# A change to a kernel

A Trainium2 kernel in raw Bass. Each change is traced through the code before it is run; then its result is given, and at the end why.

## The inputs

From the reference program:

~~~python
kernel_name = 'mk_flamingo_gated_d2_seqx_r8_a1b2dc'
~~~

The reference program's inputs, by name, type and shape:

~~~text
x: float32 [16, 128, 256]
ctx_2048: float32 [16, 128, 256]
mask_BxSxS2_ff0: float32 [16, 128, 128]
g_xattn: float32 [2]
g_ffn: float32 [2]
L0_xattn_theta_w: float32 [64, 128]
L0_xattn_theta_b: float32 [64]
L0_xattn_phi_w: float32 [64, 128]
L0_xattn_phi_b: float32 [64]
L0_xattn_g_w: float32 [64, 128]
L0_xattn_g_b: float32 [64]
L0_xattn_ln_gamma: float32 [64, 256]
L0_xattn_ln_beta: float32 [64, 256]
L0_xattn_out_w: float32 [128, 64]
L0_xattn_out_b: float32 [128]
L0_ffn_Wr: float32 [16, 256]
L0_ffn_bias: float32 [16]
L0_ffn_Wg: float32 [16, 256, 128]
L0_ffn_Wu: float32 [16, 256, 128]
L0_ffn_Wd: float32 [16, 128, 256]
L0_ffn_sWg: float32 [256, 128]
L0_ffn_sWu: float32 [256, 128]
L0_ffn_sWd: float32 [128, 256]
L1_xattn_Wq: float32 [256, 256]
L1_xattn_bq: float32 [256]
L1_xattn_Wk: float32 [256, 256]
L1_xattn_bk: float32 [256]
L1_xattn_Wv: float32 [256, 256]
L1_xattn_bv: float32 [256]
L1_ffn_gate_w: float32 [16, 256]
L1_ffn_expert_gate_up: float32 [16, 352, 256]
L1_ffn_expert_down: float32 [16, 256, 176]
L1_ffn_shared_gate_up: float32 [1408, 256]
L1_ffn_shared_down: float32 [256, 704]
L1_ffn_shared_gate_vec: float32 [1, 256]
~~~

## The kernel

This version passes the check below. Parts that the changes do not touch are left out, as marked.

~~~python
from contextlib import ExitStack
import concourse.bass as bass
from concourse import mybir
F32 = mybir.dt.float32
F32R = mybir.dt.float32r
ALU = mybir.AluOpType
ACT = mybir.ActivationFunctionType
AX_X = mybir.AxisListType.X
P = 128
NB, D = 16, 256
DC = D // P
LAT = 64
BLK = 512
NBLK = NB * P // BLK
PER = BLK // P
NE = 16
NCW = NE + 1
NL = NCW + 1
NSENT = 8
GRAIN = 16
WGU, WD = 2 * DC * P, D
WT = WGU + WD
TILES = (17, 28)
TOPK = (2, 4)
TOPK_EPS = 1e-9
LN_EPS = 1e-5
EXPERT = (P, 176)
SLOTS = 4
def gated_blocks(nc, x_in, ctx_in, mask_in, gates_in, ident_in,
                 lat_w, lat_b, lat_out_w, lat_out_b, lat_norm,
                 qkv_w, qk_b, v_b, router_w, router_b, ffn_w, out):
    with ExitStack() as ctx:
        def sb(name, shape, dt=F32):
            return ctx.enter_context(nc.sbuf_tensor(name, shape, dt))
# ... lines 35 to 38 left out
        xn = xn_comb[:, :].rearrange("p (b d) -> p b d", b=NB)
        comb = xn_comb[:, :].rearrange("p (b j n) -> p b j n", b=NBLK, j=2)
# ... lines 41 to 46 left out
        ident = sb("ident", [P, P])
        tg = sb("tg", [P, 4])
        mhalf = sb("mhalf", [P, NB])
        ones = sb("ones", [LAT, LAT])
        bn6 = sb("bn6", [P, NB, 6])
        mv = sb("mv", [P, NB, 2])
        ve = sb("ve", [P, NB])
        rstd = sb("rstd", [P, NB])
        lw = sb("lw", [P, 3, LAT])
        lb = sb("lb", [LAT, 3])
        low = sb("low", [LAT, P])
        lob = sb("lob", [P, 1])
        lnorm = sb("lnorm", [LAT, 2, D])
# ... lines 60 to 76 left out
        QT = [part(DC * BLK).rearrange("p (c n) -> p c n", c=DC) for _ in range(2)]
        KT = [part(DC * BLK).rearrange("p (c n) -> p c n", c=DC) for _ in range(2)]
# ... lines 79 to 88 left out
        mu = sb("mu", [LAT, 4, 1])
# ... lines 90 to 116 left out
        cw_rows = [nc.dram_tensor("cw_rows0", (NCW, NB * P), F32, kind="Internal").ap(),
# ... lines 118 to 126 left out
        bank = [ctx.enter_context(nc.psum_tensor(f"bank{i}", [P, BLK], F32)) for i in range(6)]
        pair_bank = ctx.enter_context(nc.psum_tensor("pair_bank", [P, DC, BLK], F32))
        bank += [pair_bank[:, c, :] for c in range(DC)]
        x_in_ok = [sem(f"x_in_ok{g}") for g in range(NBLK)]
        small_ok, later_ok, out_ok = sem("small_ok"), sem("later_ok"), sem("out_ok")
        ctx_ok = [sem(f"ctx_ok{g}") for g in range(NBLK)]
        tanh_ok, const_ok, rw_hi_ok, rw_lo_ok = sem("tanh_ok"), sem("const_ok"), sem("rw_hi_ok"), sem("rw_lo_ok")
        qkv_hi_ok, qkv_lo_ok = sem("qkv_hi_ok"), sem("qkv_lo_ok")
        N_SMALL = 9
        names = ("stats", "aggr", "var", "rstd", "xn", "xTp", "hi", "lo")
        norm = [dict(zip(names, (sem(f"norm{n}_{s}") for s in names))) for n in range(4)]
        names = ("logits", "z", "centred", "exp", "step", "cw", "cwT", "turned", "stored")
        rout = [dict(zip(names, (sem(f"router{n}_{s}") for s in names))) for n in range(2)]
        names = ("w_hi", "w_lo", "g", "u", "silu", "gu", "h", "h_hi", "h_lo", "down", "summed",
                 "turned", "x")
        ffn = [dict(zip(names, (sem(f"ffn{n}_{s}") for s in names))) for n in range(2)]
        raw_ok = [[sem(f"raw{n}_ok{s}") for s in range(SLOTS)] for n in range(2)]
        comb_ok = [[sem(f"comb{n}_ok{b}") for b in range(NBLK)] for n in range(2)]
        names = ("thph", "thph_sb", "g_sb", "sc", "max", "exp", "rec", "pT", "pT_sb", "txT", "txT_sb", "tx",
                 "tx_sb", "st", "ag", "means", "mu", "d", "q", "var", "rstd", "u", "v", "h", "w", "ctx", "res", "x")
        a0 = dict(zip(names, (sem(f"lat_{s}") for s in names)))
        names = ("vb", "proj", "proj_sb", "v", "v_sb", "sc", "sm", "max", "exp", "rec", "rt", "pT", "pT_sb", "o",
                 "res", "x")
        a1 = dict(zip(names, (sem(f"att_{s}") for s in names)))
        block = ctx.enter_context(nc.Block())
        def rounds_of(layer):
            n = TILES[layer] // SLOTS
            assert TILES[layer] - SLOTS * n <= 1
            return (n, TILES[layer] - SLOTS * n)
        def pair_done(round_, slot):
            return (round_ * 2 + slot // 2 - 1) * 2 * NBLK
        def run(steps, *stages):
            for i in range(steps):
                for lag, stage in stages:
                    if 0 <= i - lag < NB:
                        stage(i - lag)
# ... lines 163 to 168 stand in the diff
        A_SPLIT, A_FFN = 14, 19
        LOAD, NORM, LATENTS, SCORES, TURN_P, WEIGH, TURN_TX, MEAN, VAR, OUT = 0, 1, 2, 3, 4, 5, 6, 7, 8, 9
        STATS, XN, TURN_X, LOGITS, TURN_CW = 9, 10, 11, 12, 14
        B_STEPS = NB + 17
        B_SPLIT, B_FFN = 17, 22
        B_SUMS, B_XN, B_TURN, B_PROJ, B_SCORES, B_TURN_P, B_OUT = 0, 1, 2, 3, 10, 11, 12
        B_XN3, B_TURN3, B_LOGITS, B_TURN_CW = 13, 14, 15, 17
        EARLY = A_STEPS - A_FFN
        assert EARLY == B_STEPS - B_FFN and EARLY % 2 == 1
        A_THPH, A_G, A_SCORES, A_P, A_TX, A_TURNTX, A_MEANS, A_OUT = 0, 2, 6, 7, 1, 3, 4, 5
        B_SUM, B_ROWS, B_PROJECT, B_V, B_SC, B_P, B_O = 0, 2, 6, 1, 3, 4, 5
        LOGITS_BANK, CW_BANK = (A_MEANS, B_P), (A_TURNTX, B_P)
# ... lines 181 to 183 left out
        def _(sp):
            for g in range(NBLK):
                sp.dma_start(x[:, PER * g:PER * g + PER, :],
                             x_in[PER * g:PER * g + PER].rearrange("b p d -> p b d")).then_inc(x_in_ok[g], 16)
                if g == 0:
# ... lines 189 to 191 left out
                    for src, dst in small:
                        sp.dma_start(dst[:], src).then_inc(small_ok, 16)
                sp.dma_start(ctx_sb[:, PER * g:PER * g + PER, :],
                             ctx_in[PER * g:PER * g + PER].rearrange("b p d -> p b d")).then_inc(ctx_ok[g], 16)
            for src, dst in [(qkv_w, qkv_raw[:]), (qk_b, qkb[:]), (v_b, vb[:]),
                             (mask_in.rearrange("b p k -> p b k"), mask[:])]:
                sp.dma_start(dst, src).then_inc(later_ok, 16)
# ... lines 199 to 204 left out
            def load_comb(layer, t, blk, j):
                cols = slice(blk * BLK, blk * BLK + BLK)
                if layer == 0:
                    src = cw_rows[0][t, cols].unsqueeze(0).to_broadcast([P, BLK])
                    sp.dma_start(comb[:, blk, j, :], src).then_inc(comb_ok[0][blk], 16)
                else:
                    src = cw_rows[1].rearrange("(t g) n -> t g n", g=P // GRAIN)[t][:, cols]
# ... lines 212 to 235 left out
            for layer in range(2):
# ... lines 237 to 249 left out
                def body(i, last):
                    for q in range(2):
                        for b in range(NBLK):
# ... lines 253 to 258 left out
                            if more:
                                sp.wait_ge(f["h"], i * 4 * NBLK + (q * NBLK + b) * 2 + 2)
# ... lines 261 to 265 left out
            for k in range(NB):
                sp.wait_ge(ffn[1]["x"], k + 1)
# ... lines 268 to 270 left out
        def _(pool):
            pool.memset(mhalf[:], -0.5).then_inc(const_ok, 1)
            pool.memset(ones[:], 1.0 / LAT).then_inc(const_ok, 1)
            pool.memset(probs[:], -1.0).then_inc(const_ok, 1)
            pool.wait_ge(const_ok, 3)
            pool.wait_ge(small_ok, 16 * N_SMALL)
            pool.wait_ge(tanh_ok, 1)
            def row_rstd(n):
                def stage(b):
                    pool.wait_ge(norm[n]["var"], b + 1)
# ... lines 281 to 286 stand in the diff
                pool.wait_ge(a0["thph"], b + 1)
                pool.tensor_scalar(ctx_sb[:, b, :], ctx_sb[:, b, :], lob[:, 0:1], tg[:, 0:1], ALU.add, ALU.mult)\
                    .then_inc(a0["ctx"], 1)
                pool.wait_ge(a0["ctx"], b + 1)
                pool.tensor_tensor(x[:, b, :], x[:, b, :], ctx_sb[:, b, :], ALU.add).then_inc(a0["res"], 1)
            def lat_rstd(b):
# ... lines 293 to 306 stand in the diff
            act.activation(tg[:], tg[:], ACT.Tanh).then_inc(tanh_ok, 1)
            act.activation(rw_hi[:], rw_raw[:], ACT.Copy).then_inc(rw_hi_ok, 1)
            def split_rows(n, src):
                def stage(k):
                    act.wait_ge(norm[n]["xTp"], k + 1)
                    act.activation(xT_hi[:, :, k * P:k * P + P],
                                   bank[src][:, 0:D].rearrange("p (c n) -> p c n", c=DC),
                                   ACT.Copy).then_inc(norm[n]["hi"], 1)
                return stage
            def router_exp(layer):
                def stage(b):
                    if last_of_block(b):
                        g, s = b // PER, rout[layer]
                        act.wait_ge(s["centred"], g + 1)
                        act.activation(ez[:], z[:, :, 0:NE], ACT.Exp).then_inc(s["exp"], 1)
                        if layer == 1:
                            act.activation(es[:], z[:, :, NE], ACT.Exp, scale=-1.0).then_inc(s["exp"], 1)
                return stage
            def router_out(layer):
                def stage(b):
                    if last_of_block(b):
                        g, s = b // PER, rout[layer]
                        act.wait_ge(s["cwT"], g + 1)
                        if g >= 2:
                            act.wait_ge(s["stored"], (16, 32)[layer] * (g - 1))
                        act.activation(cwT[:, g % 2, :], bank[CW_BANK[layer]][0:NCW, :], ACT.Copy).then_inc(s["turned"], 1)
# ... lines 333 to 353 left out
            def early_split(layer):
                def stage(t):
                    if t < SLOTS:
                        split_tile(layer, t, 0, None)
                return stage
# ... lines 359 to 361 left out
            def early(part, layer):
                def stage(k):
                    if k < EARLY - 1:
                        part(layer, k, k % 2, k < 2)
                return stage
# ... lines 367 to 405 left out
            def experts(layer):
                n_round, left = rounds_of(layer)
                for k in range(EARLY - 1, FIRST):
                    hidden(layer, k, k % 2)
                    if k >= FIRST - 2:
                        split_tile(layer, k % 2, 1, FIRST - 2)
                def body(i, last):
                    for q in range(2):
                        for m in range(2 * NBLK):
                            hidden(layer, i * FIRST + q * 2 * NBLK + m, m % 2)
                            if m in (3, 5):
                                slot = (2 * q + 2 + (m == 5)) % SLOTS
                                r = i if q == 0 else i + 1
                                if q == 0 or not last or slot < left:
                                    split_tile(layer, slot, r, pair_done(r, slot))
                with act.Fori(1, n_round - 1) as i:
                    body(i, False)
                body(n_round - 1, True)
                for m in range(left * NBLK):
                    hidden(layer, n_round * 4 * NBLK + m, m % 2)
# ... lines 426 to 440 left out
            def exp1(b):
# ... lines 442 to 446 left out
                act.activation(pr[b % 2], sm[b % 2], ACT.Exp, bias=nmx1[:, b % 2, :],
                               accum_out=rs1[:, b % 4, :]).then_inc(a1["exp"], 1)
# ... lines 449 to 459 left out
        def _(dve):
            dve.wait_ge(small_ok, 16 * N_SMALL)
            dve.wait_ge(rw_hi_ok, 1)
            dve.tensor_tensor(rw_lo[:], rw_raw[:], rw_hi[:].bitcast(F32), ALU.subtract).then_inc(rw_lo_ok, 1)
            dve.wait_ge(tanh_ok, 1)
            dve.wait_ge(const_ok, 3)
            def row_stats(n, ready):
                def stage(b):
# ... lines 468 to 477 stand in the diff
                    s = norm[n]
                    dve.wait_ge(s["rstd"], b + 1)
                    dve.tensor_scalar(xn[:, b, :], x[:, b, :], mv[:, b, 0:1], rstd[:, b:b + 1],
                                      ALU.subtract, ALU.mult).then_inc(s["xn"], 1)
                return stage
            def split_rows(n, src):
                def stage(k):
                    dve.wait_ge(norm[n]["hi"], k + 1)
                    dst = slice(k * P, k * P + P)
# ... lines 487 to 501 stand in the diff
                    g = b // PER
                    dve.wait_ge(s["logits"], g + 1)
                    if g >= 1:
                        dve.wait_ge(s["exp"], (1 + layer) * g)
                    lg = bank[LOGITS_BANK[layer]][:, 128:128 + PER * NL].rearrange("p (b e) -> p b e", b=PER)
                    if layer == 0:
                        ins = dve.tensor_tensor(z[:, :, 0:NE], lg[:, :, 0:NE],
                                                rb[:].unsqueeze(1).to_broadcast([P, PER, NE]), ALU.add)
                    else:
                        ins = dve.tensor_copy(z[:], lg[:, :, 0:NCW])
                    ins.then_inc(s["z"], 1)
                    dve.wait_ge(s["z"], g + 1)
# ... lines 514 to 523 stand in the diff
                    step(dve.memset(top8[:, :, TOPK[layer]:8], -1.0))
                    for k in range(PER):
                        last = dve.match_replace(rest[:, k, :], top8[:, k, :], probs[:, k, :], 0.0)
                    step(last)
                    step(dve.tensor_tensor(rest[:, :, 0:NE], probs[:, :, 0:NE], rest[:, :, 0:NE], ALU.subtract))
                    step(dve.tensor_reduce(rowst[:], rest[:, :, 0:NE], AX_X, ALU.add))
                    if layer == 0:
                        step(dve.tensor_scalar(rowst[:], rowst[:], TOPK_EPS, None, ALU.add))
                    step(dve.reciprocal(rowrc[:], rowst[:]))
                    if g >= 1:
                        dve.wait_ge(s["cwT"], g)
                    if layer == 0:
                        dve.memset(cw[:, :, NE:NCW], 1.0)
                    else:
                        step(dve.tensor_scalar(es[:], es[:], 1.0, None, ALU.add))
                        dve.reciprocal(cw[:, :, NE], es[:])
                    dve.tensor_tensor(cw[:, :, 0:NE], rest[:, :, 0:NE], wide(rowrc[:]), ALU.mult)\
                        .then_inc(s["cw"], 1)
                return stage
            def split_tile(layer, t, slot):
                f = ffn[layer]
                dve.wait_ge(f["w_hi"], t + 1)
                dve.tensor_tensor(w_lo[:, slot, :], w_raw[:, slot, :], w_hi[:, slot, :].bitcast(F32),
                                  ALU.subtract).then_inc(f["w_lo"], 1)
            def add_sum(layer, downs, blk, opens=False):
# ... lines 549 to 551 left out
                if opens:
                    if blk == 0 and layer == 0:
                        dve.wait_ge(a0["res"], NB)
                    elif blk == 0:
                        dve.wait_ge(ffn[0]["turned"], NB)
                    dve.tensor_copy(dst, pair_bank[:]).then_inc(f["summed"], 1)
                    return
                dve.tensor_tensor(dst, pair_bank[:], dst, ALU.add).then_inc(f["summed"], 1)
            def hidden(layer, n, par, first, comb_at, comb_count):
# ... lines 561 to 565 left out
                dve.tensor_tensor(gu[:], sg[:, par, :], bank[2 + ffn_bank(n, par)][:, :], ALU.mult).then_inc(f["gu"], 1)
# ... lines 567 to 572 left out
            def hidden_low(layer, n, par):
                f = ffn[layer]
                dve.wait_ge(f["h_hi"], n + 1)
                dve.tensor_tensor(h_lo[:, par, :], hh[:, par, :], h_hi[:, par, :].bitcast(F32),
                                  ALU.subtract).then_inc(f["h_lo"], 1)
            def first_hidden(layer, k):
                blk, slot, opening = first_round(k)
                hidden(layer, k, k % 2, k < 2, (blk, k % 2), 32 if opening else 64)
            def first_sum_and_low(layer, k):
                if k >= 2 and k % 2 == 0:
# ... lines 583 to 588 stand in the diff
                        split_tile(layer, t, t)
                return stage
            def early(part, layer):
                def stage(k):
                    if k < EARLY - 1:
                        part(layer, k)
                return stage
            def maxes(b):
                dve.wait_ge(a0["sc"], b + 1)
                if b >= 2:
                    dve.wait_ge(a0["exp"], 2 * (b - 1))
                dve.tensor_reduce(nmx[:, b % 2, :], bank[A_SCORES][:, :].rearrange("p (c s) -> p c s", c=2), AX_X,
                                  ALU.max, negate=True).then_inc(a0["max"], 1)
            def sums(b):
                dve.wait_ge(a0["exp"], 2 * (b + 1))
                dve.reciprocal(rr[:, b % 2, :], rs[:, b % 4, :]).then_inc(a0["rec"], 1)
            def weigh_out(b):
# ... lines 606 to 609 left out
                dve.tensor_tensor(txT[b % 2].rearrange("p (c l) -> p c l", c=2),
                                  bank[A_TX][:, 0:2 * LAT].rearrange("p (c l) -> p c l", c=2),
                                  rr[:, b % 2, :].unsqueeze(2).to_broadcast([P, 2, LAT]), ALU.mult)\
                    .then_inc(a0["txT_sb"], 1)
# ... lines 614 to 619 stand in the diff
                dve.bn_aggr(txmv[:, b % 2, :], tx6[:, b % 2, :]).then_inc(a0["ag"], 1)
# ... lines 621 to 629 stand in the diff
                dve.scalar_tensor_tensor(q2[:, b % 2, :], dmu[:, b % 2, :], dmu[:, b % 2, :],
                                         txmv[:, b % 2, 1:2], ALU.mult, ALU.add).then_inc(a0["q"], 1)
            def tx_var(b):
                dve.wait_ge(a0["means"], b + 2)
                if b >= 2:
# ... lines 635 to 640 stand in the diff
                dve.wait_ge(a0["rstd"], b + 1)
                dve.wait_ge(a0["u"], b + 1)
                if b >= 2:
                    dve.wait_ge(a0["h"], b - 1)
                dve.scalar_tensor_tensor(hv[b % 2], hu[b % 2], hrstd[:, b % 2, :], lnorm[:, 1, :],
                                         ALU.mult, ALU.add).then_inc(a0["v"], 1)
            def lat_add(b):
                dve.wait_ge(a0["w"], b + 1)
# ... lines 649 to 660 stand in the diff
                    first_hidden(layer, k)
                    first_sum_and_low(layer, k)
                    if k >= FIRST - 2:
                        split_tile(layer, SLOTS + k % 2, k % 2)
# ... lines 665 to 675 stand in the diff
                                    split_tile(layer, i * SLOTS + slot, slot)
                                elif not last or slot < left:
                                    split_tile(layer, i * SLOTS + SLOTS + slot, slot)
                with dve.Fori(1, n_round - 1) as i:
                    body(i, False)
                body(n_round - 1, True)
                steps = n_round * 4 * NBLK
                for m in range(left * NBLK):
                    hidden(layer, steps + m, m % 2, False, (m, 0), n_round * 64 + 16)
# ... lines 685 to 697 stand in the diff
            dve.wait_ge(later_ok, 16 * 4)
            def masked(b):
                dve.wait_ge(a1["sc"], b + 1)
                if b >= 2:
# ... lines 702 to 707 stand in the diff
                dve.wait_ge(a1["exp"], b + 1)
                dve.reciprocal(rr1[:, b % 2, :], rs1[:, b % 4, :]).then_inc(a1["rec"], 1)
                dve.wait_ge(a1["rec"], b + 1)
                dve.tensor_scalar(rt1[:, b % 2, :], rr1[:, b % 2, :], tg[:, 1:2], None, ALU.mult)\
                    .then_inc(a1["rt"], 1)
            def att_add(b):
                dve.wait_ge(a1["rt"], b + 1)
                dve.wait_ge(a1["o"], b + 1)
                dve.wait_ge(a1["res"], b + 1)
# ... lines 717 to 730 stand in the diff
            def mm3(dst, w, xv, start=True, stop=True):
                pe.matmul(dst, w[0], xv[0], start=start, stop=False)
                pe.matmul(dst, w[0], xv[1], start=False, stop=False)
                return pe.matmul(dst, w[1], xv[0], start=False, stop=stop)
            def mm3c(dst, ws, xs):
                for c in range(len(ws)):
                    last = mm3(dst, ws[c], xs[c], start=c == 0, stop=c == len(ws) - 1)
                return last
            def xT(c, a, b):
                return (xT_hi[:, c, a:b], xT_lo[:, c, a:b])
            def turn_rows(n, dst, bank_free):
                def stage(k):
                    s = norm[n]
                    pe.wait_ge(s["xn"], k + 1)
                    if k >= 1:
                        pe.wait_ge(s["lo"], k)
                    bank_free(k)
                    for c in range(DC):
                        last = pe.transpose(bank[dst][:, c * P:c * P + P], xn[:, k, c * P:c * P + P], ident[:])
                    last.then_inc(s["xTp"], 1)
                return stage
            def turn_sums(layer, k, dst):
                for c in range(DC):
                    last = pe.transpose(bank[dst][:, c * P:c * P + P], accT[:, c, k * P:k * P + P], ident[:])
                last.then_inc(ffn[layer]["turned"], 1)
            def logits(layer, bank_free):
                def stage(b):
                    if not last_of_block(b):
                        return
                    s = rout[layer]
                    pe.wait_ge(norm[1 + 2 * layer]["lo"], b + 1)
                    bank_free(b)
                    for k in range(b - PER + 1, b + 1):
                        o = 128 + k % PER * NL
                        last = mm3c(bank[LOGITS_BANK[layer]][:, o:o + NL], [xT(c, k * P, k * P + P) for c in range(DC)],
                                    [(rw_hi[:, layer, c * NL:c * NL + NL], rw_lo[:, layer, c * NL:c * NL + NL])
                                     for c in range(DC)])
                    last.then_inc(s["logits"], 1)
                return stage
            def turn_weights(layer, bank_free):
                def stage(b):
                    if not last_of_block(b):
                        return
                    s = rout[layer]
                    pe.wait_ge(s["cw"], b // PER + 1)
                    bank_free(b)
                    for k in range(PER):
                        last = pe.transpose(bank[CW_BANK[layer]][0:NCW, k * P:k * P + P], cw[:, k, :], ident[:])
                    last.then_inc(s["cwT"], 1)
# ... lines 780 to 782 left out
            def gate_up(layer, n, blk, slot, par, first, tile):
# ... lines 784 to 787 left out
                early = isinstance(n, int) and n < EARLY
                if not first:
                    pe.wait_ge(f["silu"], n if early else n - 1)
                mm3c(bank[ffn_bank(n, par)][:, :], [(w_hi[:, slot, c * P:c * P + P], w_lo[:, slot, c * P:c * P + P])
                                       for c in range(DC)], x4).then_inc(f["g"], 1)
                if not first:
                    pe.wait_ge(f["gu"], n if early else n - 1)
# ... lines 795 to 797 left out
            def down(layer, n, slot, par, opens, closes, unit, first):
                f = ffn[layer]
                pe.wait_ge(f["h_lo"], n + 1)
                if opens and not first:
                    pe.wait_ge(f["summed"], unit)
                for c in range(DC):
                    a = WGU + c * P
                    last = mm3(pair_bank[:, c, :], (w_hi[:, slot, a:a + P], w_lo[:, slot, a:a + P]),
                               (h_hi[:, par, :], h_lo[:, par, :]), start=opens, stop=closes)
                last.then_inc(f["down"], 1)
            def first_gate_up(layer, k):
                blk, slot, _ = first_round(k)
# ... lines 810 to 815 stand in the diff
                        if k == 0:
                            banks_free()
                        first_gate_up(layer, k)
                        if k >= 1:
                            first_down(layer, k - 1)
                return stage
            def latents(b):
                pe.wait_ge(norm[0]["xn"], b + 1)
# ... lines 824 to 830 left out
                for c in range(2):
                    last = pe.matmul(bank[A_G][:, c * LAT:c * LAT + LAT], xn[:, b, c * P:c * P + P], lw[:, 2, :],
                                     start=True, stop=True)
                last.then_inc(a0["thph"], 1)
            def scores(b):
                pe.wait_ge(a0["thph_sb"], 2 * (b + 1))
                if b >= 1:
                    pe.wait_ge(a0["exp"], 2 * b)
                for c in range(2):
                    last = pe.matmul(bank[A_SCORES][:, c * D:c * D + D], thph[b % 2][:, 0, c * P:c * P + P],
                                     thph[b % 2][:, 1, :], start=True, stop=True)
                last.then_inc(a0["sc"], 1)
            def turn_p(b):
                pe.wait_ge(a0["exp"], 2 * (b + 1))
                if b >= 1:
                    pe.wait_ge(a0["pT_sb"], b)
                for j in range(2):
                    for c in range(2):
                        last = pe.transpose(bank[A_P][:, j * D + c * P:j * D + c * P + P],
                                            p_sb[b % 2][:, c, j * P:j * P + P], ident[:])
                last.then_inc(a0["pT"], 1)
            def weigh(b):
# ... lines 853 to 858 left out
                for c in range(2):
                    for j in range(2):
                        last = pe.matmul(bank[A_TX][:, c * LAT:c * LAT + LAT],
# ... lines 862 to 864 left out
            def turn_tx(b):
# ... lines 866 to 870 left out
                for c in range(2):
                    last = pe.transpose(bank[A_TURNTX][0:LAT, c * P:c * P + P], txT[b % 2][:, c * LAT:c * LAT + LAT],
                                        ident[:])
                last.then_inc(a0["tx"], 1)
            def means(b):
# ... lines 876 to 884 left out
                if b >= 1:
                    last = pe.matmul(bank[A_MEANS][0:LAT, 1:2], ones[:], q2[:, (b - 1) % 2, :], start=True, stop=True)
                if b < NB:
                    last = pe.matmul(bank[A_MEANS][0:LAT, 0:1], ones[:], txmv[:, b % 2, 0:1], start=True, stop=True)
# ... lines 889 to 906 left out
            def early_banks_free0():
                pe.wait_ge(a0["thph_sb"], 2 * NB)
                pe.wait_ge(a0["g_sb"], NB)
                pe.wait_ge(a0["exp"], 2 * NB)
# ... lines 911 to 915 left out
            def experts(layer):
                n_round, left = rounds_of(layer)
                for k in range(EARLY - 1, FIRST):
                    if k + 1 < FIRST:
                        first_gate_up(layer, k + 1)
                    else:
                        gate_up(layer, FIRST, 0, 0, 0, False, SLOTS)
                    first_down(layer, k)
                def body(i, last):
                    for k in range(FIRST):
                        n = i * FIRST + k
                        q, m = (k + 1) // (2 * NBLK), (k + 1) % (2 * NBLK)
                        if q < 2:
                            slot = 2 * q + m % 2
                            gate_up(layer, n + 1, m // 2, slot, m % 2, False,
                                    i * SLOTS + slot if m < 2 else None)
                        elif not last or left:
                            gate_up(layer, n + 1, 0, 0, 0, False, i * SLOTS + SLOTS)
# ... lines 934 to 939 stand in the diff
                for m in range(left * NBLK):
                    n = n_round * 4 * NBLK + m
                    if m + 1 < left * NBLK:
                        gate_up(layer, n + 1, m + 1, 0, (m + 1) % 2, False, None)
                    down(layer, n, 0, m % 2, True, True, n_round * 2 * NBLK + m, False)
                return n_round * 2 * NBLK + left * NBLK
            pe.wait_ge(norm[1]["lo"], NB)
            pe.wait_ge(rout[0]["turned"], NBLK)
            units = experts(0)
# ... lines 949 to 951 left out
            def sums_to_rows(k):
                pe.wait_ge(ffn[0]["summed"], units)
                if k >= 1:
                    pe.wait_ge(ffn[0]["x"], k)
                turn_sums(0, k, B_SUM)
            def project(b):
                B, j = b // PER, b % PER
                pe.wait_ge(norm[2]["lo"], PER * B + PER)
# ... lines 960 to 969 left out
            def scores1(b):
# ... lines 971 to 974 left out
                for c in range(DC):
                    last = pe.matmul(bank[B_SC][:, 0:P], QT[B % 2][:, c, o:o + P], KT[B % 2][:, c, o:o + P],
                                     start=c == 0, stop=c == DC - 1)
                last.then_inc(a1["sc"], 1)
            def turn_p1(b):
                step = b + B_TURN_P
# ... lines 981 to 985 left out
                if turned := blocks_before(step, B_TURN_CW):
                    pe.wait_ge(rout[1]["turned"], turned)
                pe.transpose(bank[B_P][:, 0:P], pr[b % 2], ident[:]).then_inc(a1["pT"], 1)
            def weigh1(b):
# ... lines 990 to 993 left out
                if (turned := b + B_OUT - B_TURN3) >= 1:
                    pe.wait_ge(norm[3]["lo"], turned)
                pe.matmul(bank[B_O][:, 0:D], prT[b % 2], V_sb[b % 4], start=True, stop=True).then_inc(a1["o"], 1)
            def logits1_bank_free(b):
                step = b + B_LOGITS
                pe.wait_ge(a1["pT_sb"], min(step - B_TURN_P + 1, NB))
                if turned := blocks_before(step, B_TURN_CW):
                    pe.wait_ge(rout[1]["turned"], turned)
            def weights1_bank_free(b):
                step = b + B_TURN_CW
                pe.wait_ge(a1["pT_sb"], min(step - B_TURN_P + 1, NB))
                pe.wait_ge(rout[1]["z"], blocks_before(step, B_LOGITS))
            pe.wait_ge(qkv_lo_ok, 1)
            def rows3_bank_free(k):
                pe.wait_ge(a1["x"], min(k + B_TURN3 - B_OUT + 1, NB))
            def early_banks_free1():
                pe.wait_ge(ffn[0]["x"], NB)
                pe.wait_ge(norm[2]["lo"], NB)
                pe.wait_ge(a1["proj_sb"], NB)
            run(B_STEPS, (B_OUT, weigh1), (B_SUMS, sums_to_rows), (B_SCORES, scores1), (B_TURN_P, turn_p1),
                (B_TURN, turn_rows(2, B_ROWS, lambda k: None)), (B_PROJ + PER - 1, project), (B_SCORES, values),
                (B_TURN3, turn_rows(3, B_O, rows3_bank_free)), (B_LOGITS, logits(1, logits1_bank_free)),
# ... lines 1016 to 1027 stand in the diff
        return w.reshape(n, P, DC, P).transpose(0, 3, 2, 1).reshape(n, P, DC * P)
    return np.ascontiguousarray(np.concatenate([turned(gate), turned(up), down.reshape(n, P, D)], axis=2))
def kernel(**inputs):
# ... lines 1031 to 1036 left out
    def wide(v):
        return c(np.broadcast_to(v.reshape(1, -1), (P, v.size)))
# ... lines 1039 to 1081 left out
~~~

## The check

Each version is built for the chip and then run in the instruction-level simulator with its race detector on. The run must end, and the outputs must be finite and agree with the reference within bounds. A version can fail by a data race, a semaphore race, a deadlock, NaN or inf, wrong values, a read of memory that it has not written, or a refusal by the build. The simulator fills memory that was never written with NaN and refuses most reads of bytes that still belong to an earlier tile.

## Change 1, to the kernel above

~~~diff
--- before.py
+++ after.py
@@ -163,6 +163,11 @@
         def last_of_block(b):
             return b % PER == PER - 1
         FIRST = SLOTS * NBLK
+        def final_batches(k):
+            a = 2 * (k - FIRST + 2 * NBLK - 2)
+            if k == FIRST:
+                return list(range(a, NB))
+            return list(range(a, a + 2)) if a >= 0 else []
         def first_round(k):
             return k // SLOTS, k % SLOTS, k % SLOTS < 2
         A_STEPS = NB + 14
@@ -281,6 +286,13 @@
                     pool.tensor_tensor(rstd[:, b:b + 1], ve[:, b:b + 1], mhalf[:, 0:1], ALU.pow)\
                         .then_inc(norm[n]["rstd"], 1)
                 return stage
+            def normalise(n):
+                def stage(b):
+                    s = norm[n]
+                    pool.wait_ge(s["rstd"], b + 1)
+                    pool.tensor_scalar(xn[:, b, :], x[:, b, :], mv[:, b, 0:1], rstd[:, b:b + 1],
+                                       ALU.subtract, ALU.mult).then_inc(s["xn"], 1)
+                return stage
             def add_context(b):
                 pool.wait_ge(norm[0]["xn"], b + 1)
                 pool.wait_ge(ctx_ok[b // PER], 16)
@@ -293,14 +305,15 @@
                 pool.wait_ge(a0["var"], b + 1)
                 pool.tensor_tensor(hrstd[:, b % 2, :], hve[:, b % 2, :], mhalf[0:LAT, 0:1], ALU.pow)\
                     .then_inc(a0["rstd"], 1)
-            run(A_STEPS, (VAR, lat_rstd), (STATS, row_rstd(1)), (LATENTS, add_context), (LOAD, row_rstd(0)))
+            run(A_STEPS, (VAR, lat_rstd), (STATS, row_rstd(1)), (NORM, normalise(0)), (LATENTS, add_context),
+                (LOAD, row_rstd(0)))
             pool.wait_ge(later_ok, 16 * 4)
             pool.tensor_scalar(vb[:], vb[:], tg[:, 1:2], None, ALU.mult).then_inc(a1["vb"], 1)
             pool.wait_ge(a1["vb"], 1)
             def add_v_bias(b):
                 pool.wait_ge(norm[2]["xn"], b + 1)
                 pool.tensor_tensor(x[:, b, :], x[:, b, :], vb[:], ALU.add).then_inc(a1["res"], 1)
-            run(B_STEPS, (B_SUMS, row_rstd(2)), (B_XN, add_v_bias), (B_OUT, row_rstd(3)))
+            run(B_STEPS, (B_XN, normalise(2)), (B_XN, add_v_bias), (B_SUMS, row_rstd(2)), (B_OUT, row_rstd(3)))
         @block.scalar
         def _(act):
             act.wait_ge(small_ok, 16 * N_SMALL)
@@ -468,10 +481,12 @@
                     s = norm[n]
                     ready(b)
                     dve.bn_stats(bn6[:, b, :], x[:, b, :]).then_inc(s["stats"], 1)
+                return stage
+            def row_aggregate(n):
+                def stage(b):
+                    s = norm[n]
                     dve.wait_ge(s["stats"], b + 1)
                     dve.bn_aggr(mv[:, b, :], bn6[:, b, :]).then_inc(s["aggr"], 1)
-                    dve.wait_ge(s["aggr"], b + 1)
-                    dve.tensor_scalar(ve[:, b:b + 1], mv[:, b, 1:2], LN_EPS, None, ALU.add).then_inc(s["var"], 1)
                 return stage
             def normalise(n):
                 def stage(b):
@@ -487,15 +502,24 @@
                     dve.tensor_tensor(xT_lo[:, :, dst], bank[src][:, 0:D].rearrange("p (c n) -> p c n", c=DC),
                                       xT_hi[:, :, dst].bitcast(F32), ALU.subtract).then_inc(norm[n]["lo"], 1)
                 return stage
-            def router(layer):
-                s = rout[layer]
+            def row_eps(n):
+                def stage(b):
+                    dve.wait_ge(norm[n]["aggr"], b + 1)
+                    dve.tensor_scalar(ve[:, b:b + 1], mv[:, b, 1:2], LN_EPS, None, ALU.add)\
+                        .then_inc(norm[n]["var"], 1)
+                return stage
+            def stepper(layer):
                 done = [0]
                 def step(ins):
                     done[0] += 1
-                    ins.then_inc(s["step"], 1)
-                    dve.wait_ge(s["step"], done[0])
-                def wide(v):
-                    return v.unsqueeze(2).to_broadcast([P, PER, NE])
+                    ins.then_inc(rout[layer]["step"], 1)
+                    dve.wait_ge(rout[layer]["step"], done[0])
+                return step
+            steps_of = [stepper(0), stepper(1)]
+            def wide(v):
+                return v.unsqueeze(2).to_broadcast([P, PER, NE])
+            def router_logits(layer):
+                s, step = rout[layer], steps_of[layer]
                 def stage(b):
                     if not last_of_block(b):
                         return
@@ -514,10 +538,23 @@
                     step(dve.tensor_reduce(rowst[:], z[:, :, 0:NE], AX_X, ALU.max))
                     dve.tensor_tensor(z[:, :, 0:NE], z[:, :, 0:NE], wide(rowst[:]), ALU.subtract)\
                         .then_inc(s["centred"], 1)
-                    dve.wait_ge(s["exp"], (1 + layer) * (g + 1))
+                return stage
+            def router_probs(layer):
+                s, step = rout[layer], steps_of[layer]
+                def stage(b):
+                    if not last_of_block(b):
+                        return
+                    dve.wait_ge(s["exp"], (1 + layer) * (b // PER + 1))
                     step(dve.tensor_reduce(rowst[:], ez[:], AX_X, ALU.add))
                     step(dve.reciprocal(rowrc[:], rowst[:]))
                     step(dve.tensor_tensor(probs[:, :, 0:NE], ez[:], wide(rowrc[:]), ALU.mult))
+                return stage
+            def router_top(layer):
+                s, step = rout[layer], steps_of[layer]
+                def stage(b):
+                    if not last_of_block(b):
+                        return
+                    g = b // PER
                     for k in range(PER):
                         last = dve.max(top8[:, k, :], probs[:, k, 0:NE])
                     step(last)
@@ -583,6 +620,13 @@
                     u = k // 2 - 1
                     add_sum(layer, k, u // 2, opens=u % 2 == 0)
                 hidden_low(layer, k, k % 2)
+            def add_ffn(layer, src):
+                def stage(k):
+                    f = ffn[layer]
+                    dve.wait_ge(f["turned"], k + 1)
+                    dve.scalar_tensor_tensor(x[:, k, :], bank[src(k)][:, 0:D], tg[:, 2 + layer:3 + layer],
+                                             x[:, k, :], ALU.mult, ALU.add).then_inc(f["x"], 1)
+                return stage
             def early_split(layer):
                 def stage(t):
                     if t < SLOTS:
@@ -614,6 +658,7 @@
             def tx_stats(b):
                 dve.wait_ge(a0["tx_sb"], b + 1)
                 dve.bn_stats(tx6[:, b % 2, :], tx[b % 4]).then_inc(a0["st"], 1)
+            def tx_aggregate(b):
                 dve.wait_ge(a0["st"], b + 1)
                 if b >= 2:
                     dve.wait_ge(a0["means"], b - 1)
@@ -621,9 +666,11 @@
             def tx_mean(b):
                 dve.wait_ge(a0["means"], b + 1)
                 dve.tensor_copy(mu[:, b % 4, :], bank[A_MEANS][0:LAT, 0:1]).then_inc(a0["mu"], 1)
+            def tx_deviation(b):
                 dve.wait_ge(a0["mu"], b + 1)
                 dve.tensor_tensor(dmu[:, b % 2, :], txmv[:, b % 2, 0:1], mu[:, b % 4, :], ALU.subtract)\
                     .then_inc(a0["d"], 1)
+            def tx_square(b):
                 dve.wait_ge(a0["d"], b + 1)
                 if b >= 2:
                     dve.wait_ge(a0["means"], b)
@@ -635,6 +682,8 @@
                     dve.wait_ge(a0["rstd"], b - 1)
                 dve.tensor_scalar(hve[:, b % 2, :], bank[A_MEANS][0:LAT, 1:2], LN_EPS, None, ALU.add)\
                     .then_inc(a0["var"], 1)
+            def tx_centred(b):
+                dve.wait_ge(a0["mu"], b + 1)
                 dve.scalar_tensor_tensor(hu[b % 2], tx[b % 4], mu[:, b % 4, :], lnorm[:, 0, :],
                                          ALU.subtract, ALU.mult).then_inc(a0["u"], 1)
             def tx_scaled(b):
@@ -649,12 +698,14 @@
                 dve.wait_ge(a0["res"], b + 1)
                 dve.scalar_tensor_tensor(x[:, b, :], bank[A_OUT][:, 0:D], tg[:, 0:1], x[:, b, :],
                                          ALU.mult, ALU.add).then_inc(a0["x"], 1)
-            run(A_STEPS, (A_FFN + 1, early(first_hidden, 0)), (SCORES, maxes), (WEIGH, weigh_out), (MEAN, tx_mean), (VAR, tx_var),
-                (TURN_X, split_rows(1, A_TX)), (TURN_TX, tx_stats), (OUT, lat_add), (VAR, tx_scaled),
-                (STATS, row_stats(1, lambda b: dve.wait_ge(a0["x"], b + 1))), (XN, normalise(1)),
-                (LOAD, row_stats(0, lambda b: dve.wait_ge(x_in_ok[b // PER], 16))), (SCORES, sums),
-                (NORM, normalise(0)), (LOGITS, router(0)), (A_SPLIT, early_split(0)),
-                (A_FFN + 1, early(first_sum_and_low, 0)))
+            run(A_STEPS, (A_FFN + 1, early(first_hidden, 0)), (SCORES, maxes), (WEIGH, weigh_out),
+                (MEAN, tx_mean), (VAR, tx_var), (MEAN, tx_deviation), (VAR, tx_centred), (MEAN, tx_square),
+                (LOGITS + 1, router_top(0)), (TURN_X, split_rows(1, A_TX)), (VAR, tx_scaled),
+                (LOGITS, router_logits(0)), (OUT, lat_add),
+                (LOAD, row_stats(0, lambda b: dve.wait_ge(x_in_ok[b // PER], 16))), (TURN_TX, tx_stats),
+                (LOAD, row_aggregate(0)), (STATS, row_stats(1, lambda b: dve.wait_ge(a0["x"], b + 1))),
+                (TURN_TX, tx_aggregate), (LOAD, row_eps(0)), (STATS, row_aggregate(1)), (SCORES, sums), (STATS, row_eps(1)), (XN, normalise(1)),
+                (LOGITS, router_probs(0)), (A_SPLIT, early_split(0)), (A_FFN + 1, early(first_sum_and_low, 0)))
             def experts(layer):
                 n_round, left = rounds_of(layer)
                 for k in range(EARLY - 1, FIRST):
@@ -665,11 +716,15 @@
                 def body(i, last):
                     for q in range(2):
                         for m in range(2 * NBLK):
-                            n = i * FIRST + q * 2 * NBLK + m
+                            k = q * 2 * NBLK + m
+                            n = i * FIRST + k
                             hidden(layer, n, m % 2, False, (m // 2, m % 2), i * 64 + (q + 1) * 32)
                             if m % 2 == 0:
                                 add_sum(layer, n, (m // 2 - 1) % NBLK)
                             hidden_low(layer, n, m % 2)
+                            if last and layer == 1:
+                                for b in final_batches(k - 1):
+                                    add_ffn(1, lambda k: 4 + k % 2)(b)
                             if m in (3, 5):
                                 slot = (2 * q + 2 + (m == 5)) % SLOTS
                                 if q == 0:
@@ -685,13 +740,6 @@
                     add_sum(layer, steps + m, (m - 1) % NBLK)
                     hidden_low(layer, steps + m, m % 2)
                 add_sum(layer, steps + left * NBLK, NBLK - 1)
-            def add_ffn(layer, src):
-                def stage(k):
-                    f = ffn[layer]
-                    dve.wait_ge(f["turned"], k + 1)
-                    dve.scalar_tensor_tensor(x[:, k, :], bank[src(k)][:, 0:D], tg[:, 2 + layer:3 + layer],
-                                             x[:, k, :], ALU.mult, ALU.add).then_inc(f["x"], 1)
-                return stage
             experts(0)
             dve.wait_ge(qkv_hi_ok, 1)
             dve.tensor_tensor(qkv_lo[:], qkv_raw[:], qkv_hi[:].bitcast(F32), ALU.subtract).then_inc(qkv_lo_ok, 1)
@@ -702,6 +750,7 @@
                     dve.wait_ge(a1["exp"], b - 1)
                 dve.scalar_tensor_tensor(sm[b % 2], bank[B_SC][:, 0:P], float(D) ** -0.5, mask[:, b, :],
                                          ALU.mult, ALU.add).then_inc(a1["sm"], 1)
+            def masked_max(b):
                 dve.wait_ge(a1["sm"], b + 1)
                 dve.tensor_reduce(nmx1[:, b % 2, :], sm[b % 2], AX_X, ALU.max, negate=True).then_inc(a1["max"], 1)
             def att_scale(b):
@@ -717,14 +766,15 @@
                 dve.scalar_tensor_tensor(x[:, b, :], bank[B_O][:, 0:D], rt1[:, b % 2, :], x[:, b, :],
                                          ALU.mult, ALU.add).then_inc(a1["x"], 1)
             run(B_STEPS, (B_FFN + 1, early(first_hidden, 1)), (B_OUT, att_add),
-                (B_SUMS, add_ffn(0, lambda k: B_SUM)),
+                (B_SUMS, add_ffn(0, lambda k: B_SUM)), (B_SCORES, masked),
+                (B_OUT, row_stats(3, lambda b: dve.wait_ge(a1["x"], b + 1))),
                 (B_SUMS, row_stats(2, lambda b: dve.wait_ge(ffn[0]["x"], b + 1))),
-                (B_SCORES, masked), (B_XN3, normalise(3)), (B_XN, normalise(2)),
-                (B_OUT, row_stats(3, lambda b: dve.wait_ge(a1["x"], b + 1))),
-                (B_TURN, split_rows(2, B_ROWS)), (B_TURN_P, att_scale), (B_TURN3, split_rows(3, B_O)),
-                (B_LOGITS, router(1)), (B_SPLIT, early_split(1)), (B_FFN + 1, early(first_sum_and_low, 1)))
+                (B_LOGITS + 1, router_top(1)), (B_SCORES, masked_max), (B_XN3, normalise(3)),
+                (B_OUT, row_aggregate(3)), (B_SUMS, row_aggregate(2)), (B_OUT, row_eps(3)), (B_SUMS, row_eps(2)),
+                (B_TURN, split_rows(2, B_ROWS)), (B_TURN_P, att_scale), (B_LOGITS, router_logits(1)), (B_TURN3, split_rows(3, B_O)),
+                (B_LOGITS, router_probs(1)), (B_SPLIT, early_split(1)), (B_FFN + 1, early(first_sum_and_low, 1)))
             experts(1)
-            for k in range(NB):
+            for k in final_batches(FIRST - 1) + final_batches(FIRST):
                 add_ffn(1, lambda k: 4 + k % 2)(k)
         @block.tensor
         def _(pe):
@@ -810,6 +860,12 @@
                 gate_up(layer, k, blk, slot, k % 2, k == 0, slot if k < SLOTS else None)
             def first_down(layer, k):
                 down(layer, k, k % SLOTS, k % 2, k % 2 == 0, k % 2 == 1, k // 2, k == 0)
+            def final_rows(k):
+                units = TILES[1] // 2 * NBLK
+                pe.wait_ge(ffn[1]["summed"], units - NBLK + k // PER + 1)
+                if k >= 2:
+                    pe.wait_ge(ffn[1]["x"], k - 1)
+                turn_sums(1, k, 4 + k % 2)
             def early_ffn(layer, banks_free):
                 def stage(k):
                     if k < EARLY:
@@ -934,6 +990,9 @@
                         q, m = k // (2 * NBLK), k % (2 * NBLK)
                         down(layer, n, 2 * q + m % 2, k % 2, m % 2 == 0, m % 2 == 1,
                              i * 2 * NBLK + k // 2, False)
+                        if last and layer == 1:
+                            for b in final_batches(k):
+                                final_rows(b)
                 with pe.Fori(1, n_round - 1) as i:
                     body(i, False)
                 body(n_round - 1, True)
@@ -1016,12 +1075,9 @@
                 (B_TURN_CW, turn_weights(1, weights1_bank_free)), (B_FFN, early_ffn(1, early_banks_free1)))
             pe.wait_ge(a1["v_sb"], NB)
             pe.wait_ge(a1["sm"], NB)
-            units = experts(1)
-            pe.wait_ge(ffn[1]["summed"], units)
-            for k in range(NB):
-                if k >= 2:
-                    pe.wait_ge(ffn[1]["x"], k - 1)
-                turn_sums(1, k, 4 + k % 2)
+            experts(1)
+            for k in final_batches(FIRST):
+                final_rows(k)
 def _tiles(gate, up, down, np):
     n = gate.shape[0] // P
     def turned(w):
~~~

### Trace

1. Diff in order.
 - Top: `final_batches(k)` is added; it holds indices only.
 - Pool: `normalise(n)` is added, reading x, mv and rstd, writing xn and incrementing `norm[n]["xn"]`. It runs for n=0 at lag NORM=1 and for n=2 at B_XN.
 - Vector rows: `row_stats` is split into `row_stats`, `row_aggregate` (mv, `aggr`) and `row_eps` (ve, `var`).
 - Router: split into `router_logits`, `router_probs` and `router_top`, with one shared step counter per layer.
 - `add_ffn` moves up.
 - Latent path: `tx_aggregate`, `tx_deviation`, `tx_square` and `tx_centred` become separate stages (tx6, txmv, dmu, q2, hu).
 - Vector run A is reordered, and `router_top(0)` gets lag 13.
 - Vector experts body: in the last round of layer 1, `add_ffn` is interleaved.
 - `masked_max` is split off, and run B is reordered with `router_top(1)` at lag 16.
 - PE: `final_rows` is added and called in the last round of layer 1; the tail shrinks. It uses banks 4 and 5, accT, and `summed`, `turned`, `x`.

2. Pool operands. `pool.tensor_scalar(xn[:, b, :], x[:, b, :], mv[:, b, 0:1], rstd[:, b:b + 1], ...)` uses SBUF only, with two fp32 pointer scalars. `add_context` already has that form. rstd comes from Pool itself and is waited with `pool.wait_ge(s["rstd"], b + 1)`. mv comes from Vector: `row_eps` waits `aggr` before it increments `var`, and `row_rstd` waits `var`. x follows the same chain, because `row_stats` waits the load or `ffn[0]["x"]`. Every read is ordered.

3. Can anything overwrite Pool's inputs while it reads them? `add_context(b)` waits `norm[0]["xn"]` b+1 before it changes x. `add_v_bias(b)` waits `norm[2]["xn"]` likewise. Vector's second mv write, `row_aggregate(1)(b)`, follows a wait on `a0["x"]`. That needs `lat_add`, which waits `a0["res"]`, which Pool issues after the xn wait. For norm 3 the chain is `a1["x"]` ← `a1["res"]` ← xn. ve and rstd columns follow the same chains.

4. xn shares bytes with comb. Pool's first norm 2 write, b=0, needs `var` from Vector after `experts(0)`. There `hidden_low` waited on `h_hi`, which follows h, so the comb reads are over. The norm 1 write of xn[b] by Vector needs norm 1 rstd, itself behind `a0["x"]` and `thph`, hence behind the latents reads. The comb load waits at lines 237-249 are left out; norms 1 and 3, the last xn writes before each comb phase, stay on Vector as before.

5. Pool/PE/Vector cycle in run A? At Pool step i the order is `lat_rstd(i-8)`, `row_rstd(1)(i-9)`, `normalise(0)(i-1)`, `add_context(i-2)`, `row_rstd(0)(i)`. `normalise(0)(i-1)` uses the rstd of Pool step i-1. PE `latents(b)` at step b+2 needs Pool step b+1, which needs Vector step b+1. Trip b=0: rstd in step 0, xn in step 1, latents in step 2. Trip b=15: steps 15, 16, 17. `add_context(i-2)` needs latents of PE step i. Vector `tx_scaled(i-8)` needs only `lat_rstd`, first in Pool's step, after `tx_var(i-8)`, which sits earlier in Vector's step. No cycle forms.

6. Latent stages. In one Vector step come `tx_mean(i-7)`, `tx_var(i-8)`, `tx_deviation(i-7)`, `tx_centred(i-8)`, `tx_square(i-7)`. For b=0: mu at step 7; deviation waits mu ≥ 1; square waits d ≥ 1. `tx_var(0)` at step 8 waits means ≥ 2, whose matmul needs q2 of b=0 from step 7. `tx_centred` now carries its own `dve.wait_ge(a0["mu"], b + 1)`. hu[b%2] was last read by `tx_scaled(b-2)`; `lat_add(b-2)` at step b+7 waited w, which comes after v. dmu, q2 and txmv reuse two trips later lies behind means waits. For b=15, `tx_var` falls in step 23 with means ≥ 17, and the printed `if b >= 1` / `if b < NB` in `means` serve a seventeenth call.

7. Does the bank A_MEANS sharing between logits and means lose an order? PE's waits for it are left out, but the mu, var and z increments keep their bank reads. The relations that the semaphores carried survive: mu(b) before q(b), var(b) before u(b). No wait on them is removed.

8. Router split. `done` is shared, so counts follow program order: logits(g) and probs(g) in step 4g+15, top(g) in step 4g+16, logits(g+1) in step 4g+19. The counter is monotonic, each wait follows its own increment, and rowst, probs and rest are not touched in between. The removed exp wait reappears in `router_probs` as `(1 + layer) * (b // PER + 1)`. In layer 1, es is read in top(g) before centred(g+1) permits ACT to rewrite it. PE `turn_weights(0)` at step b+14 waits `cw` from step b+13; layer 1 has b+17 against b+16. The last top is step 28 of 30 and step 31 of 33, so all four blocks run. `top(g)` waits cwT ≥ g, from PE step 4g+13.

9. Could an earlier `router_logits` close a cycle? It needs PE `logits(i-12)` at step i, which needs norm 1 lo from step i-1. In run B, PE's printed order before logits is weigh1, sums_to_rows, scores1, turn_p1, turn_rows(2), project, values, turn_rows(3). Their printed Vector needs in the same step are a1 x (`att_add`, second), while norm 3 lo and ffn x are from the previous step. All precede `router_logits`. Moving `split_rows(3)` after it is harmless, since logits(b) needs lo(b) of step b+14. The stage order of PE's run A is left out; its visible same-step sources (mu, var, txT_sb) precede too. `first_down`'s same-step h_lo is the same last stage as before.

10. Run B rows. `masked_max` waits sm b+1; nmx1[b%2] is protected by exp ≥ b-1 in `masked`. `row_stats(2)` waits ffn x from `add_ffn`, earlier in the step. PE `turn_rows(2)(i-2)` needs Pool's `normalise(2)` of step i-1, whose rstd is from step i-2.

11. Final batches. FIRST=16, so a=2(k-10): k=10 gives 0,1; 11 gives 2,3; up to k=15 giving 10,11; k=16 gives 12 to 15. All 16 appear once. Layer 1 has 28 tiles, 7 rounds, none left, 56 units. `final_rows(0)` waits summed ≥ 53. In round 6 Vector sums at k=0,2,4,6,8,10 reach 48,49,50,51,52,53, and the sum at k=10 is block 0 of the second pair: accT block 0 is final. Blocks 1 and 2 reach 54 at k=12 and 55 at k=14, when PE starts batches 4 and 8. Block 3 reaches 56 after the body, when PE starts batch 12.

12. Interleaving deadlock? PE k=10: down(10), rows 0 and 1, no x wait. Vector k=11: hidden, `hidden_low`, then `add_ffn` 0 and 1. PE k=11: down(11) has its h_lo, then row 2 waits x ≥ 1. PE k=12: down(12) needs `hidden_low(12)`, behind Vector's add of 0,1 and `add_sum` needing down(11), which PE issued before row 2. Row 4 waits x ≥ 3, given after `hidden_low(12)`. Last: PE k=15 rows 10,11 wait x ≥ 9,10; Vector gave 8,9 after `hidden_low(15)`. Then the sum to 56, then 10 and 11 to 15 against PE's matching waits. It closes.

13. Banks 4 and 5 under the last round. `final_rows(k)` waits `x ≥ k-1`, so row k-2 has been read. `ffn_bank` is left out. The early phase waits for banks 0, 2, 6 and 7 owners, and the pair bank takes 6 and 7; `bank[2 + ffn_bank]` with two parities fits banks 0 to 3 later. Should it reach 4 or 5, a collision would follow, but no printed line says so.

14. Names: `turn_sums` precedes `final_rows`; `add_ffn` stands before `experts`. `units` keeps layer 0's value for `sums_to_rows`.

15. Weighing: no printed line yields a fault. The riskiest new access is PE's write of banks 4 and 5 inside the expert round, closed by `pe.wait_ge(ffn[1]["x"], k - 1)` and the `summed` wait; the remaining doubt is the unseen `ffn_bank`. The version is expected to pass.

Verdict before the run: it passes the check (chance of passing: 87 in 100).

### Result

The version passed the check.

## Why change 1 passed

A near version was refused by the build:

~~~text
AssertionError: tensor_scalar on nc.gpsimd: op0=add and op1=pow must each be one of bypass, add, subtract, mult, max, min, is_equal, is_gt, is_ge, is_le, is_lt, the Pool engine's TENSOR_SCALAR op set (neuron-cc: NCC_IXCG966 "Instruction engine check failed (Pool)"; a bit-vector op pair is a Vector-engine-only form there, NCC_IBIR766). not_equal and the bit-vector ops run on nc.vector.tensor_scalar; divide, pow, mod and abs_max on neither engine's tensor_scalar
  line 274, in gated_blocks: @block.gpsimd
  line 307, in _: run(A_STEPS, (VAR, lat_rstd), (STATS, row_rstd(1)), (NORM, normalise(0)), (LATENTS, add_context),
  line 161, in run: stage(i - lag)
[cut]
~~~

From that version to this one:

~~~diff
--- before.py
+++ after.py
@@ -51,4 +51,5 @@
         bn6 = sb("bn6", [P, NB, 6])
         mv = sb("mv", [P, NB, 2])
+        ve = sb("ve", [P, NB])
         rstd = sb("rstd", [P, NB])
         lw = sb("lw", [P, 3, LAT])
@@ -133,5 +134,5 @@
         qkv_hi_ok, qkv_lo_ok = sem("qkv_hi_ok"), sem("qkv_lo_ok")
         N_SMALL = 9
-        names = ("stats", "aggr", "rstd", "xn", "xTp", "hi", "lo")
+        names = ("stats", "aggr", "var", "rstd", "xn", "xTp", "hi", "lo")
         norm = [dict(zip(names, (sem(f"norm{n}_{s}") for s in names))) for n in range(4)]
         names = ("logits", "z", "centred", "exp", "step", "cw", "cwT", "turned", "stored")
@@ -282,6 +283,6 @@
             def row_rstd(n):
                 def stage(b):
-                    pool.wait_ge(norm[n]["aggr"], b + 1)
-                    pool.tensor_scalar(rstd[:, b:b + 1], mv[:, b, 1:2], LN_EPS, -0.5, ALU.add, ALU.pow)\
+                    pool.wait_ge(norm[n]["var"], b + 1)
+                    pool.tensor_tensor(rstd[:, b:b + 1], ve[:, b:b + 1], mhalf[:, 0:1], ALU.pow)\
                         .then_inc(norm[n]["rstd"], 1)
                 return stage
@@ -501,4 +502,10 @@
                     dve.tensor_tensor(xT_lo[:, :, dst], bank[src][:, 0:D].rearrange("p (c n) -> p c n", c=DC),
                                       xT_hi[:, :, dst].bitcast(F32), ALU.subtract).then_inc(norm[n]["lo"], 1)
+                return stage
+            def row_eps(n):
+                def stage(b):
+                    dve.wait_ge(norm[n]["aggr"], b + 1)
+                    dve.tensor_scalar(ve[:, b:b + 1], mv[:, b, 1:2], LN_EPS, None, ALU.add)\
+                        .then_inc(norm[n]["var"], 1)
                 return stage
             def stepper(layer):
@@ -698,5 +705,5 @@
                 (LOAD, row_stats(0, lambda b: dve.wait_ge(x_in_ok[b // PER], 16))), (TURN_TX, tx_stats),
                 (LOAD, row_aggregate(0)), (STATS, row_stats(1, lambda b: dve.wait_ge(a0["x"], b + 1))),
-                (TURN_TX, tx_aggregate), (SCORES, sums), (STATS, row_aggregate(1)), (XN, normalise(1)),
+                (TURN_TX, tx_aggregate), (LOAD, row_eps(0)), (STATS, row_aggregate(1)), (SCORES, sums), (STATS, row_eps(1)), (XN, normalise(1)),
                 (LOGITS, router_probs(0)), (A_SPLIT, early_split(0)), (A_FFN + 1, early(first_sum_and_low, 0)))
             def experts(layer):
@@ -764,6 +771,6 @@
                 (B_SUMS, row_stats(2, lambda b: dve.wait_ge(ffn[0]["x"], b + 1))),
                 (B_LOGITS + 1, router_top(1)), (B_SCORES, masked_max), (B_XN3, normalise(3)),
-                (B_OUT, row_aggregate(3)), (B_SUMS, row_aggregate(2)), (B_TURN, split_rows(2, B_ROWS)),
-                (B_TURN_P, att_scale), (B_LOGITS, router_logits(1)), (B_TURN3, split_rows(3, B_O)),
+                (B_OUT, row_aggregate(3)), (B_SUMS, row_aggregate(2)), (B_OUT, row_eps(3)), (B_SUMS, row_eps(2)),
+                (B_TURN, split_rows(2, B_ROWS)), (B_TURN_P, att_scale), (B_LOGITS, router_logits(1)), (B_TURN3, split_rows(3, B_O)),
                 (B_LOGITS, router_probs(1)), (B_SPLIT, early_split(1)), (B_FFN + 1, early(first_sum_and_low, 1)))
             experts(1)
~~~

The easiest place to break was the row inverse square root, because the change splits its epsilon step away from `row_stats` while Pool raises to the power. Two lines keep it right. `row_eps` runs `dve.tensor_scalar(ve[:, b:b + 1], mv[:, b, 1:2], LN_EPS, None, ALU.add)`. Pool then does `pool.tensor_tensor(rstd[:, b:b + 1], ve[:, b:b + 1], mhalf[:, 0:1], ALU.pow)` after waiting on `norm[n]["var"]`.

The near version fused both into `pool.tensor_scalar(..., LN_EPS, -0.5, ALU.add, ALU.pow)` behind `aggr`, and the build refused it. The message states the rule: both ops of a Pool `tensor_scalar` must be in a listed set, and `pow` is allowed on neither engine's `tensor_scalar`. The new Pool `normalise` uses `ALU.subtract, ALU.mult`, both in the set.

The order also closes. `row_eps` waits `aggr`, and Pool waits `var`, then `rstd`. `add_context` and `add_v_bias` wait `xn` before changing x. In the last round, `final_rows(0)` waits `summed` ≥ 53, which Vector's sum at k=10 gives, and bank reuse waits `ffn[1]["x"]` ≥ k-1. The pass settles the checker only; a chip run is not run.

The trace in hindsight. The forecast was right. Steps 3, 5 and 12 carried it for order: the x, mv and rstd chain, the Pool lags, and the PE and Vector interleave. The counts 48 to 53, 54, 55 and 56 in step 11 recount correctly.

Step 2 left the near version's risk open: it tested memory and the form of the pointer scalars, but never whether `subtract` and `mult` are legal Pool ops, nor the `pow` form in `row_rstd`.

Step 5 is false in "needs only `lat_rstd`": `tx_scaled` also waits `a0["u"]`, and `a0["h"]` for b ≥ 2.

Step 13's "banks 0, 2, 6 and 7 owners" names bank 7 from no printed wait in `early_banks_free0`. Its layout of banks 0 to 3 was a guess about the left-out `ffn_bank`. Steps 4, 7 and 9 also leaned on left-out lines. The pass settles these doubts for the checker.

To carry over. When elementwise work moves to Pool or a two-op step is split or fused, check each op against the set the build allows for that instruction on that engine, as well as the waits on its inputs.
